# A change to a kernel

A Trainium2 kernel in raw Bass. Each change is traced through the code before it is run; then its result is given, and at the end why.

## The inputs

The reference program's inputs, by name, type and shape:

~~~text
x: float32 [4, 96, 96, 256]
L0_conv_w_init: float32 [1, 1, 256, 256]
L0_conv_b_init: float32 [256]
L0_conv_w_off: float32 [4, 3, 3, 64, 18]
L0_conv_b_off: float32 [4, 18]
L0_conv_w_dw: float32 [4, 3, 3, 1, 576]
L0_conv_b_dw: float32 [4, 576]
L0_conv_w_pw: float32 [4, 1, 1, 576, 64]
L0_conv_b_pw: float32 [4, 64]
L1_conv_W_in: float32 [1024, 256]
L1_conv_conv_w: float32 [512, 1, 4]
L1_conv_conv_b: float32 [512]
L1_conv_W_out: float32 [256, 512]
~~~

## The kernel

This version passes the check below. Parts that the changes do not touch are left out, as marked.

~~~python
from contextlib import ExitStack
import concourse.bass as bass
from concourse import mybir
F32 = mybir.dt.float32
I32 = mybir.dt.int32
ALU = mybir.AluOpType
ACT = mybir.ActivationFunctionType
AXIS = mybir.AxisListType
ds = bass.ds
B, H, W, C = 4, 96, 96, 256
P = 128
NPIX = H * W
ROWS = 4
BLK = ROWS * W
NBLK = H // ROWS
NPAIR = NBLK // 2
NTOT = B * NBLK
PT = BLK // P
CT = C // P
GROUPS = 4
CG = C // GROUPS
TAPS = 9
SLOTS = 2 * TAPS
KT = TAPS
WIN = (ROWS + 2) * W
TROW = 2 * CG
RUN = 2 * TROW
UNITS = CT * PT
BANKS = 3 * UNITS // 2
PHASES = CT * NBLK
SUMS = PHASES + CT
CHUNK = NPIX // PHASES
CROWS = CHUNK // W
XEDGE, YEDGE = float(W - 1), float(H - 1)
EXPAND = 512
MT = EXPAND // P
TAPS1 = 4
HALO = TAPS1 - 1
NORMS = B - 1
LOADS = 8
PART = NPIX // LOADS
QUARTERS = 4
QROWS = H // QUARTERS
XRUN = 3
XGROUPS = W // XRUN
STEPROWS = QROWS + 1
SLOTS_PAIR = 4
NAT = ((0, 5), (5, 5), (10, 4))
NATROWS = 14
AHEAD = (H - NATROWS) // 2
RING = 6
EPS = 1e-5
POOL_DMA = ("xin", "gat")
START = 2
SLOT = [[h * (TAPS - 1) + k if k < TAPS - 1 else 2 * (TAPS - 1) + h for k in range(TAPS)] for h in range(2)]
def bc(ap, shape):
    return ap.broadcast_to(shape)
def makers(nc, ctx, tag, sems):
    def sb(name, shape, dt=F32):
        return ctx.enter_context(nc.sbuf_tensor(tag + name, shape, dt))
    def ps(name, shape):
        return ctx.enter_context(nc.psum_tensor(tag + name, shape, F32))
    def sem(name):
        made = ctx.enter_context(nc.semaphore(tag + name))
        if not name.startswith(POOL_DMA):
            sems.append(made)
        return made
    return sb, ps, sem
STEPS = 6
def tiles_of(stats):
    return [part[:, t, :, :].rearrange("p n k -> p (n k)") for part in stats for t in range(part.shape[1])]
def vector_moments(dve, done, stats, mv, moments, s_moments):
    for t, tile in enumerate(tiles_of(stats)):
        a = dve.bn_aggr(mv[:, t, :], tile)
    done(a, 2)
    dve.tensor_copy(moments[:, :, 0], mv[:, :, 0])
    done(dve.tensor_tensor(moments[:, :, 1], mv[:, :, 0], mv[:, :, 0], ALU.mult), 3)
    dve.tensor_tensor(moments[:, :, 1], moments[:, :, 1], mv[:, :, 1], ALU.add).then_inc(s_moments, 1)
def vector_variance(dve, done, sums, gm, var, s_var):
    done(dve.tensor_copy(gm.rearrange("p c k -> p (c k)"), sums), 4)
    done(dve.tensor_tensor(var, gm[:, :, 0], gm[:, :, 0], ALU.mult), 5)
    dve.tensor_tensor(var, gm[:, :, 1], var, ALU.subtract).then_inc(s_var, 1)
def vector_coef(dve, done, std, gm, scale, shift, s_coef):
    done(dve.reciprocal(scale, std), 6)
    dve.scalar_tensor_tensor(out=shift, in0=gm[:, :, 0], scalar=-1.0, in1=scale,
                             op0=ALU.mult, op1=ALU.mult).then_inc(s_coef, 1)
def halves(table):
    return (table[W:, :].rearrange("(g n) c -> n g c", g=GROUPS)[:, :, 0:CG],
            table[:GROUPS * NPIX, :].rearrange("(g n) c -> n g c", g=GROUPS)[:, :, CG:TROW])
class Held:
    def __init__(self, nc, ctx):
        def sb(name, shape):
            return ctx.enter_context(nc.sbuf_tensor("held_" + name, shape, F32))
# ... lines 94 to 108 left out
        self.cw = sb("cw", [P, MT, TAPS1])
        self.cb = sb("cb", [P, MT])
        self.wo = sb("wo", [P, MT, C])
def phase_main(nc, d, held, y_t, tables, x1_t, out):
# ... lines 113 to 119 left out
    with ExitStack() as ctx:
# ... lines 121 to 154 left out
        LATE = (B - 2, B - 1)
# ... lines 156 to 165 left out
        PAIR = XRUN * GROUPS * TROW
# ... lines 167 to 197 left out
        po = ps("po", [P, 512])
# ... lines 199 to 227 left out
        s_yp = sem("yp")
# ... lines 229 to 238 left out
        s_u = sem("u")
        s_us = sem("us")
        s_yb = sem("yb")
        s_hal = sem("hal")
        s_ops = sem("ops")
        s_ob = sem("ob")
# ... lines 245 to 251 left out
        def once(name):
            return ctx.enter_context(nc.semaphore("a_" + name))
# ... lines 254 to 288 left out
        FOLDED = ((wpw, "w_pw"), (wdw, "w_dw"), (wpw8, "w_pw8"), (bdw, "b_dw"), (bpw, "b_pw"))
        CONSTS = ((held.gavg, "gavg"), (held.bcol, "b_init_col"), (held.wi, "w_init"), (held.brow, "b_init_row"))
        OFFSETS = ((held.woff, "w_off"), (held.boff, "b_off"), (held.ident, "ident"), (held.gridxy, "grid"),
                   (held.gbase, "gbase"))
        LAST = ((held.win, "w_in"), (held.cw, "conv_w"), (held.cb, "conv_b"), (held.wo, "w_out"))
        FIRST, SECOND = slice(0, CT), slice(CT, 2 * CT)
        OFF_AT, TURN_AT = 6, 8
        GATHERED = 16 * SLOTS
        def slot_of(r):
            return r % SLOTS_PAIR
        def stores_before(r):
            return sum(1 for k in range(r + 1, QROWS) if slot_of(k) == slot_of(r))
        TSTORES = 2 * CROWS
        def every_image(eng, image):
            image(0, True, False)
            eng.sem_inc(s_gate, 1)
            with eng.Fori(1, B - 1) as b:
                image(b, True, True)
            image(B - 1, False, True)
        def every_phase(eng, phase):
            phase(0, 0, True, False)
            eng.sem_inc(s_gate, 1)
            with eng.Fori(0, NBLK - 1) as i:
                phase(i, 1, False, False)
                phase(i + 1, 0, False, False)
            phase(NBLK - 1, 1, False, False)
        def first_image(eng, phase):
            last = (AHEAD - 1) // CT
            phase(0, 0, True, True)
            eng.sem_inc(s_gate, 1)
            with eng.Fori(0, last) as i:
                phase(i, 1, False, True)
                phase(i + 1, 0, False, True)
            phase(last, 1, False, False)
            with eng.Fori(last + 1, NBLK - 1) as i:
                phase(i, 0, False, False)
                phase(i, 1, False, False)
            phase(NBLK - 1, 0, False, False)
            phase(NBLK - 1, 1, False, False)
        def chunk_of(b, w):
            return PHASES * b + w, PHASES * (b - 1) + w
        def bank_of(g, q, c):
            k = 3 * (PT * g + q) + c
            return k % 2, k // 2
        block = ctx.enter_context(nc.Block())
        @block.sync
        def _(sp):
            for j in range(LOADS):
                part = slice(j * PART, (j + 1) * PART)
                sp.dma_start(whole[:, :, part], x_img[0, :, :, part]).then_inc(s_image[j], 16)
            for dst, name in OFFSETS:
                sp.dma_start(dst[:], d[name]).then_inc(s_offw, 16)
            for dst, name in FOLDED:
                sp.dma_start(dst, d[name]).then_inc(s_folded, 16)
            for s in sems:
                sp.sem_inc(s, START)
            sp.sem_inc(s_go, 1)
            for dst, name in LAST:
                sp.dma_start(dst[:], d[name]).then_inc(s_lastw, 16)
            sp.wait_ge(s_blank, 1)
            for b in range(B):
                for r in (0, H + 1):
                    sp.dma_start(y_rows[:, :, b, r * W:(r + 1) * W], zero).then_inc(s_border, 16)
            for k, table in enumerate(tables):
                cols = CG if k else TROW
                sp.dma_start(table[:W, 0:cols], zero[0:W, :, :].rearrange("p c n -> p (c n)")[:, 0:cols]
                             ).then_inc(s_border, 16)
            def store_pairs(r):
                sp.wait_ge(s_near, STEPROWS - r)
# ... lines 358 to 361 left out
                for a in range(QUARTERS):
# ... lines 363 to 366 left out
                    src = pairs[slot_of(r)][part].rearrange("p g j h c -> p g (j h c)")
                    sp.dma_start(dst, src).then_inc(s_pair_out[slot_of(r)], 16)
            def load_ring(k):
                if k >= RING:
                    sp.wait_ge(s_rung, k - RING + 1)
                sp.dma_start(ring[k % RING], x_img[1, :, :, k * BLK:(k + 1) * BLK]).then_inc(s_ring[k % RING], 16)
# ... lines 373 to 383 left out
            def load_window(b, i, w, ahead):
                sp.wait_ge(s_off, START + NBLK * b + i + 1)
                if isinstance(b, int) and b == 0:
                    sp.wait_ge(s_y0_out, START + (16 * w if ahead else 16 * AHEAD))
                if isinstance(i, int) and i == NBLK - 1:
                    last = b == B - 1
                    if not last:
                        sp.wait_ge(s_yt_out, START + 16 * (PHASES * b + (ROWS + 1 + CROWS - 1) // CROWS))
                    src = y_rows[:, :, 0:1, 0:WIN] if last else y_rows[:, :, ds(b + 1, 1), 0:WIN]
                else:
                    src = y_rows[:, :, ds(b, 1), ds((i + 1) * BLK, WIN)]
                sp.dma_start(ywin[:], src.rearrange("p c b n -> p c (b n)")).then_inc(s_ywin, 16)
            def store_x1(b, i, g, done):
                sp.wait_ge(s_res, START + done)
                sp.dma_start(x1_rows[:, g, ds(b, 1), ds(i * BLK, BLK)].rearrange("p b n -> p (b n)"), x1[:]
                             ).then_inc(s_x1_out, 16)
            def load_residual(b, i, g):
                sp.dma_start(xres[:], x_pad[g, :, ds(b * NPIX + i * BLK, BLK)]).then_inc(s_xres, 16)
            def image(b, after, before):
                def phase(i, g, first, ahead):
                    w = CT * i + g
                    a, c = chunk_of(b, w)
                    if ahead:
                        sp.wait_ge(s_x0n, START + w)
                        sp.dma_start(xr, x_rows[:, :, ds((NATROWS + 1) * W + w * CHUNK, CHUNK)]).then_inc(s_x0, 16)
                    if g == 0:
                        load_window(b, i, w, ahead)
                    if after:
                        sp.wait_ge(s_xna, START + a)
                        sp.dma_start(xa, x_rows[:, :, ds(W + (b + 1) * NPIX + w * CHUNK, CHUNK)]
                                     ).then_inc(s_xa, 16)
                    if before:
                        sp.wait_ge(s_ops, START + c)
                        sp.dma_start(xr, x1_rows[:, :, ds(b - 1, 1), ds(W + w * CHUNK, CHUNK)]
                                     .rearrange("p c b n -> p c (b n)")).then_inc(s_xr, 16)
                    if first:
                        sp.wait_ge(s_res, START + SUMS * b)
                    elif g:
                        store_x1(b, i, 0, SUMS * b + w)
                    else:
                        store_x1(b, i - 1, 1, SUMS * b + w)
                    load_residual(b, i, g)
                    if not before:
                        sp.wait_ge(s_taken, START + w)
                        for k, img in enumerate(LATE):
                            sp.dma_start(late[:, k, :, :], x_rows[:, :, ds(W + img * NPIX + w * CHUNK, CHUNK)]
                                         ).then_inc(s_late, 16)
                    if after:
                        sp.wait_ge(s_yp, START + a + 1)
                        for q in range(CROWS):
                            rows = ds((CROWS * w + q) * W, W)
                            src = yp[0:W, q, :].rearrange("p (g c) -> p g c", g=GROUPS)
                            for half in halves(tables[b + 1]):
                                sp.dma_start(half[rows, :, :], src).then_inc(s_table, 16)
                if before:
                    sp.wait_ge(s_yt_out, START + 16 * PHASES * b)
# ... lines 440 to 447 left out
            def with_peeled(eng, phase):
                phase(0, 0, True, False)
                eng.sem_inc(s_gate, 1)
                with eng.Fori(0, NBLK - 2) as i:
                    phase(i, 1, False, False)
                    phase(i + 1, 0, False, False)
                phase(NBLK - 2, 1, False, False)
                phase(NBLK - 1, 0, False, False)
                phase(NBLK - 1, 1, False, False)
# ... lines 457 to 499 left out
        def _(act):
            for dst, name in CONSTS:
                act.dma_start(dst[:], d[name]).then_inc(s_const, 16)
            def offsets(n):
                act.wait_ge(s_off, START + n + 1)
                act.wait_ge(s_oft, START + n)
                act.activation(offs[:], poff[:, 0:BLK], ACT.Identity, bias=held.boff[:, 0:1]).then_inc(s_offs, 1)
            def keep(n, g, q):
                for c in range(3):
                    bank, filled = bank_of(g, q, c)
                    act.wait_ge(s_tr[bank], START + BANKS * n + filled + 1)
                    act.activation(st[g][:, 3 * c:3 * c + 3, 2 * W + q * P:2 * W + (q + 1) * P],
                                   ptr[bank][:, 0:3 * P].rearrange("p (t n) -> p t n", t=3), ACT.Copy
                                   ).then_inc(s_tev[bank], 1)
            def next_halo(g, convs):
                act.wait_ge(s_cv, START + convs)
                act.activation(st[g][:, :, 0:2 * W], st[g][:, :, ROWS * W:WIN], ACT.Copy).then_inc(s_halo[g], 1)
            def normalise(dst, src, scales, shifts):
                for c in range(CT):
                    a = act.activation(dst[:, c, :], src[:, c, :], ACT.Identity,
                                       bias=shifts[:, c:c + 1], scale=scales[:, c:c + 1])
                return a
            def branches(c, m):
                act.wait_ge(s_xz, START + MT * c + m + 1)
                act.wait_ge(s_hal, START + c)
                act.wait_ge(s_yb, START + MT * c)
                act.activation(xb[:, m, HALO:], pxz[1 - m % 2][:, 0:CHUNK], ACT.Copy)
                act.activation(sz[:, m, :], pxz[1 - m % 2][:, 256:256 + CHUNK], ACT.Silu).then_inc(s_xb, 1)
            def nat_in(k):
                first, n = NAT[k]
                if k == 1:
                    act.wait_ge(s_nat_p, 1)
                normalise(nat_x[k], whole[:, :, first * W:(first + n) * W], held.coefs[:, 0, 0:CT],
                          held.coefs[:, 1, 0:CT]).then_inc(s_nat_x, 1)
# ... lines 534 to 560 left out
            def output(c, row):
                act.wait_ge(s_ops, START + c + 1)
                act.wait_ge(s_out, START + 16 * c)
                act.activation(ob[0:W, :, :], po[0:W, :].rearrange("p (q c) -> p q c", q=CROWS), ACT.Copy
                               ).then_inc(s_ob, 1)
                act.wait_ge(s_ob, START + c + 1)
                act.dma_start(out_rows[:, ds(row, CROWS), :], ob[0:W, :, :]).then_inc(s_out, 16)
            act.wait_ge(s_eps, 1)
            act.wait_ge(s_var0, 1)
            act.activation(std[:, FIRST], var[:, FIRST], ACT.Sqrt, bias=held.eps[:, 0:1]).then_inc(s_std0, 1)
            act.wait_ge(s_coef0, 1)
            act.wait_ge(s_const, 16 * len(CONSTS))
# ... lines 573 to 588 left out
            act.wait_ge(s_var0, 2)
            act.activation(std[:, SECOND], var[:, SECOND], ACT.Sqrt, bias=held.eps[:, 0:1]).then_inc(s_std0, 1)
            act.wait_ge(s_coef0, 2)
            act.wait_ge(s_lastw, 16 * len(LAST))
            def image(b, after, before):
                def phase(i, g, first, ahead):
                    n = NBLK * b + i
                    w = CT * i + g
                    a, c = chunk_of(b, w)
                    if ahead:
                        act.wait_ge(s_x0, START + 16 * (w + 1))
                        act.wait_ge(s_y0c, START + w)
                        normalise(xn, xr, held.coefs[:, 0, 0:CT], held.coefs[:, 1, 0:CT]).then_inc(s_x0n, 1)
                    if after:
                        act.wait_ge(s_xa, START + 16 * (a + 1))
                        act.wait_ge(s_yq, START + a)
                        if first and before:
                            act.wait_ge(s_coef, START + b)
                            act.wait_ge(s_shift, START + b - 1)
                        normalise(xna, xa, held.coefs[:, 0, CT:2 * CT], held.coefs[:, 1, CT:2 * CT]).then_inc(s_xna, 1)
                    act.wait_ge(s_halo[g], START + n)
                    keep(n, g, 0)
                    if before and not first:
                        output(c - 1, CROWS * (w - 1) + (b - 1) * H)
                    keep(n, g, 1)
                    if after:
                        act.wait_ge(s_yc, START + a + 1)
                        act.wait_ge(s_yt_out, START + 16 * a)
                        for m in range(CT):
                            e = act.activation(ych[:, m, :], pxz[0][:, m * 256:m * 256 + CHUNK], ACT.Identity,
                                               bias=held.bcol[:, m:m + 1])
                        e.then_inc(s_ych, 1)
                        act.wait_ge(s_ych, START + a + 1)
                        act.dma_start(y_rows[:, :, ds(b + 1, 1), ds(w * CHUNK + W, CHUNK)]
                                      .rearrange("p c b n -> p c (b n)"), ych[:]).then_inc(s_yt_out, 16)
                    if ahead:
                        act.wait_ge(s_y0c, START + w + 1)
                        act.wait_ge(s_y0_out, START + 16 * w)
                        for m in range(CT):
                            e = act.activation(ahead_y[:, m, :], pxz[1][:, m * 256:m * 256 + CHUNK], ACT.Identity,
                                               bias=held.bcol[:, m:m + 1])
                        e.then_inc(s_y0ch, 1)
                        act.wait_ge(s_y0ch, START + w + 1)
                        act.dma_start(y_rows[:, :, 0, ds(w * CHUNK + (NATROWS + 1) * W, CHUNK)], ahead_y
                                      ).then_inc(s_y0_out, 16)
                    if before:
                        act.wait_ge(s_xr, START + 16 * (c + 1))
                        act.wait_ge(s_xz, START + MT * c)
                        if first:
                            act.wait_ge(s_coef, START + b)
                        normalise(xn, xr, held.coefs[:, 0, 0:CT], held.coefs[:, 1, 0:CT]).then_inc(s_xn, 1)
                    keep(n, g, 2)
                    if g == 0:
                        offsets(n + 1)
                    if before:
                        for m in range(MT):
                            branches(c, m)
                        for m in range(MT):
                            act.wait_ge(s_u, START + MT * c + m + 1)
                            act.activation(u[:, m, :], u[:, m, :], ACT.Silu, bias=held.cb[:, m:m + 1]
                                           ).then_inc(s_us, 1)
                    if not first:
                        next_halo(1 - g, SUMS * b + w)
                (every_phase if before else first_image)(act, phase)
                if before:
                    output(PHASES * b - 1, b * H - CROWS)
                next_halo(1, SUMS * b + PHASES)
                act.wait_ge(s_var, START + b + 1)
                norms = slice(0, CT if before else NORMS * CT)
                act.activation(std[:, norms], var[:, norms], ACT.Sqrt, bias=held.eps[:, 0:1]).then_inc(s_std, 1)
            every_image(act, image)
            act.wait_ge(s_y0_out, START + 16 * AHEAD)
            act.wait_ge(s_yt_out, START + 16 * PHASES * (B - 1))
            act.wait_ge(s_out, START + 16 * PHASES * (B - 1))
        @block.tensor
        def _(pe):
            ORDER = [(0, 1), (0, 0), (0, 2), (1, 0), (1, 2), (2, 0), (2, 2), (1, 1), (2, 1)]
            def columns(rows, dx, base, n_rows):
                src = rows.rearrange("p (r w) -> p r w", w=W)[:, base:base + n_rows, :]
                if dx == 1:
                    return src, slice(0, W)
                if dx == 0:
                    return src[:, :, 0:W - 1], slice(1, W)
                return src[:, :, 1:W], slice(0, W - 1)
            def conv_offsets(n):
                pe.wait_ge(s_ywin, START + 16 * (n + 1))
                for g in range(CT):
                    pe.wait_ge(s_idx[g], START + n)
                for a, (dy, dx) in enumerate(ORDER):
                    for g in range(CT):
                        src, cols = columns(ywin[:, g, :], dx, dy, ROWS)
                        dst = poff[g * CG:(g + 1) * CG, 0:BLK].rearrange("p (r w) -> p r w", w=W)[:, :, cols]
                        mm = pe.matmul(dst, held.woff[:, g, 3 * dy + dx, :], src, start=a == 0, stop=a == TAPS - 1,
                                       skip_group_check=True)
                mm.then_inc(s_off, 1)
            def turn_offsets(n):
                pe.wait_ge(s_offs, START + n + 1)
                for q in range(PT):
                    mm = pe.transpose(poff[:, q * P:(q + 1) * P], offs[:, q * P:(q + 1) * P], held.ident[:])
                mm.then_inc(s_oft, 1)
            def turn_samples(n, g, q):
                pe.wait_ge(s_samp[g][q], START + n + 1)
                for c in range(3):
                    bank, filled = bank_of(g, q, c)
                    pe.wait_ge(s_tev[bank], START + BANKS * n + filled)
                    for j in range(3):
                        t = 2 * (3 * c + j)
                        mm = pe.transpose(ptr[bank][:, j * P:(j + 1) * P],
                                          samp[:, t:t + 2, :].rearrange("p s c -> p (s c)"), held.ident[:])
                    mm.then_inc(s_tr[bank], 1)
# ... lines 699 to 713 left out
            def make_y(a, c, before):
# ... lines 715 to 722 left out
                mm.then_inc(s_yc, 1)
                pe.wait_ge(s_yp, START + a)
                if before:
                    pe.wait_ge(s_ob, START + c)
                for q in range(CROWS):
                    for k in range(CT):
# ... lines 729 to 731 left out
            def y_ahead(w):
                pe.wait_ge(s_x0n, START + w + 1)
                pe.wait_ge(s_y0ch, START + w)
                for m in range(CT):
                    for k in range(CT):
                        mm = pe.matmul(pxz[1][:, m * 256:m * 256 + CHUNK], held.wi[:, k, m * P:(m + 1) * P],
                                       xn[:, k, :], start=k == 0, stop=k == CT - 1)
                mm.then_inc(s_y0c, 1)
            def branches(a, c, m, after):
                if m == 0:
                    pe.wait_ge(s_xn, START + c + 1)
                pe.wait_ge(s_xb, START + MT * c + max(0, m - 1))
                if m == 1 and after:
                    pe.wait_ge(s_ych, START + a + 1)
                for part in range(2):
                    for k in range(CT):
                        mm = pe.matmul(pxz[1 - m % 2][:, part * 256:part * 256 + CHUNK],
                                       held.win[:, k, part * EXPAND + m * P:part * EXPAND + (m + 1) * P],
                                       xn[:, k, :], start=k == 0, stop=k == CT - 1)
                mm.then_inc(s_xz, 1)
            def project(a, c, after):
                pe.wait_ge(s_yb, START + MT * (c + 1))
                if after:
                    pe.wait_ge(s_yp, START + a + 1)
                else:
                    pe.wait_ge(s_ob, START + c)
                for q in range(CROWS):
                    dst = po[0:W, q * C:(q + 1) * C]
# ... lines 760 to 762 left out
                    for k in range(CT):
                        mm = pe.matmul(dst[:, k * P:(k + 1) * P], xr[:, k, q * W:(q + 1) * W], held.ident[:],
                                       start=False, stop=True, skip_group_check=True)
                mm.then_inc(s_ops, 1)
            def group_sums(of, number, bank):
                pe.wait_ge(s_sums0, number)
                pe.matmul(bank[:, 0:2 * CT], held.gavg[:], moments[:, of, :].rearrange("p c k -> p (c k)"),
                          start=True, stop=True, skip_group_check=True).then_inc(s_gsum0, 1)
            def nat_product(k):
                n = NAT[k][1] * W
                pe.wait_ge(s_nat_x, k + 1)
                if k > 0:
                    pe.wait_ge(s_nat_y, k)
                for m in range(CT):
                    for c in range(CT):
                        mm = pe.matmul(pxz[m][:, 0:n], held.wi[:, c, m * P:(m + 1) * P], nat_x[k][:, c, :],
                                       start=c == 0, stop=c == CT - 1)
                mm.then_inc(s_nat_p, 1)
            def step_product(i):
                n = P if i else P - XGROUPS
                pe.wait_ge(s_xs, i + 1)
                if i > 1:
                    pe.wait_ge(s_near, i - 1)
                for j in range(XRUN):
                    for c in range(CT):
                        mm = pe.matmul(by_pixel[i % 2][j // 2][0:n, (j % 2) * C:(j % 2 + 1) * C],
                                       xs[i % 2][:, c, j * P:j * P + n], held.wi[:, c, :],
                                       start=c == 0, stop=c == CT - 1)
                mm.then_inc(s_pix, 1)
            def biases():
                pe.wait_ge(s_folded, 16 * len(FOLDED))
                pe.wait_ge(s_coef0, 1)
                for g in range(CT):
                    pe.matmul(pwt[:, g:g + 1], wpw8[:, g, :], bdw[:, g, KT - 1:KT], start=True, stop=False,
                              skip_group_check=True)
                    for h in range(2):
                        for j in range(4):
                            mm = pe.matmul(pwt[h * CG:(h + 1) * CG, g:g + 1], wpw[:, g, 4 * h + j, :],
                                           bdw[:, g, 4 * h + j:4 * h + j + 1], start=False, stop=j == 3,
                                           skip_group_check=True)
                mm.then_inc(s_bias, 1)
# ... lines 804 to 823 left out
            pe.wait_ge(s_lastw, 16 * len(LAST))
            def image(b, after, before):
                def phase(i, g, first, ahead):
                    n = NBLK * b + i
                    w = CT * i + g
                    a, c = chunk_of(b, w)
                    turn_samples(n, g, 0)
                    if before and not first:
                        project(a - 1, c - 1, after)
                    turn_samples(n, g, 1)
                    if after:
                        make_y(a, c, before)
                    if ahead:
                        y_ahead(w)
                    turn_samples(n, g, 2)
                    if g == 0:
                        conv_offsets(n + 1)
                    if before:
                        branches(a, c, 0, after)
                        branches(a, c, 1, after)
                    if g == 0:
                        turn_offsets(n + 1)
                    if before:
                        branches(a, c, 2, after)
                        branches(a, c, 3, after)
                    pe.wait_ge(s_zero[g], START + b + 1)
                    pe.wait_ge(s_halo[g], START + n)
                    for k in range(1, 3):
                        bank, filled = bank_of(g, PT - 1, k)
                        pe.wait_ge(s_tev[bank], START + BANKS * n + filled + 1)
                    conv(g, ORDER, ROWS, SUMS * b + w)
# ... lines 855 to 869 left out
        def _(dve):
# ... lines 871 to 876 left out
            def chain(of, number, bank):
                def done(ins, step):
                    ins.then_inc(s_chain0, 1)
                    dve.wait_ge(s_chain0, (number - 1) * STEPS + step)
                vector_moments(dve, done, [stats0[:, of, :, :]], mv[:, of, :], moments[:, of, :], s_sums0)
                dve.wait_ge(s_gsum0, number)
                vector_variance(dve, done, bank[:, 0:2 * CT], gm[:, of, :], var[:, of], s_var0)
                dve.wait_ge(s_std0, number)
                vector_coef(dve, done, std[:, of], gm[:, of, :], held.coefs[:, 0, of], held.coefs[:, 1, of], s_coef0)
            def sums(of, k, tile):
                for c in range(CT):
                    a = dve.bn_stats(stats0[:, of.start + c, k, :], tile[:, c, :])
                return a
            def evict(i):
# ... lines 891 to 902 left out
                dve.tensor_tensor(dst[:, :, 2, :], banks[1][0:n, 0:C].rearrange("p (g c) -> p g c", g=GROUPS),
                                  brow, ALU.add).then_inc(s_near, 1)
            def fold(k):
                g, j = k % CT, KT - 1 - k // CT
                if j == KT - 1:
                    dve.tensor_tensor(held.wf8[:, g, :, :], bc(wdw[:, g, j, :].unsqueeze(2), [P, TAPS, P]),
                                      bc(wpw8[:, g, :].unsqueeze(1), [P, TAPS, P]), ALU.mult).then_inc(s_fold, 1)
                else:
                    dve.tensor_tensor(held.wf[:, g, j, :, :], bc(wdw[:, g, j, :].unsqueeze(2), [P, TAPS, CG]),
                                      bc(wpw[:, g, j, :].unsqueeze(1), [P, TAPS, CG]), ALU.mult).then_inc(s_fold, 1)
            LINKS = 9
            TURNS = 2
            def indices(n, g):
                def done(ins, step):
                    ins.then_inc(s_chain, 1)
                    dve.wait_ge(s_chain, START + (CT * n + g) * LINKS + step)
                dve.wait_ge(s_oft, START + n + 1)
                off = poff[:, 0:PT * P].rearrange("p (q o) -> p q o", o=P)[:, :, g * CG:g * CG + 2 * SLOTS]
                off = off.rearrange("p q (x t) -> p q x t", x=2)
                dve.tensor_tensor(loc[:, :, 0, :], held.gridxy[:, :, 0, :], off[:, :, 0, :], ALU.add)
                done(dve.scalar_tensor_tensor(out=loc[:, :, 1, :], in0=held.gridxy[:, :, 1, :], scalar=grow[:, 0:1],
                                              in1=off[:, :, 1, :], op0=ALU.add, op1=ALU.add), 1)
                done(dve.tensor_scalar(loc[:], loc[:], 0.0, XEDGE, ALU.max, ALU.min), 2)
                done(dve.tensor_copy(ri[:], loc[:]), 3)
                done(dve.tensor_copy(rf[:], ri[:]), 4)
                done(dve.tensor_tensor(f1[:], rf[:], loc[:], ALU.is_gt), 5)
                done(dve.tensor_tensor(f0[:], rf[:], f1[:], ALU.subtract), 6)
                done(dve.tensor_scalar(f1[:], f0[:], 1.0, XEDGE, ALU.add, ALU.min), 7)
                dve.tensor_tensor(w2[:, :, :, :, 0], f1[:], loc[:], ALU.subtract)
                dve.tensor_tensor(w2[:, :, :, :, 1], loc[:], f0[:], ALU.subtract)
                done(dve.tensor_scalar(f0[:], f0[:], XEDGE - 1.0, None, ALU.min), 8)
                for side in range(2):
                    dve.tensor_tensor(wt[g][:, :, :, side, :],
                                      bc(w2[:, :, 0, :, side].unsqueeze(3), [P, PT, SLOTS, 2]),
                                      w2[:, :, 1, :, :], ALU.mult)
                done(dve.scalar_tensor_tensor(out=rf[:, :, 0, :], in0=f0[:, :, 1, :], scalar=float(W),
                                              in1=f0[:, :, 0, :], op0=ALU.mult, op1=ALU.add), 9)
                dve.tensor_tensor(idx[g][:], rf[:, :, 0, :], held.gbase[:, g, :, :], ALU.add).then_inc(s_idx[g], 1)
                dve.wait_ge(s_idx[g], START + n + 1)
            def next_block(n):
                def done(ins, step):
                    ins.then_inc(s_turn, 1)
                    dve.wait_ge(s_turn, START + n * TURNS + step)
                done(dve.tensor_scalar(grow[:], grow[:], float(ROWS), None, ALU.add), 1)
                done(dve.scalar_tensor_tensor(out=grow[:], in0=grow[:], scalar=float(H), in1=grow[:],
                                              op0=ALU.is_lt, op1=ALU.mult), 2)
            def interpolate(n, g, q):
                u_ = PT * g + q
                v = corners[q].rearrange("p t (k c) -> p (t k) c", k=4)
                dve.wait_ge(s_gat[g][q], GATHERED * (n + 1))
                dve.tensor_tensor(v, v, bc(wt[g][:, q, :, :, :].rearrange("p t x y -> p (t x y)").unsqueeze(2),
                                           [P, 4 * SLOTS, CG]), ALU.mult).then_inc(s_mix, 1)
                dve.wait_ge(s_mix, START + UNITS * n + u_ + 1)
                k = 3 * u_ - 1
                dve.wait_ge(s_tr[k % 2], START + BANKS * n + k // 2 + 1)
                dve.tensor_reduce(samp[:], corners[q].rearrange("p t (k c) -> p t c k", k=4), AXIS.X, ALU.add
                                  ).then_inc(s_samp[g][q], 1)
            def residual(g, slot, number):
                dve.wait_ge(s_cv, START + number + 1)
                dve.wait_ge(s_xres, START + 16 * (number + 1))
                dve.wait_ge(s_x1_out, START + 16 * number)
                dve.wait_ge(s_stat, START + number)
                dve.scalar_tensor_tensor(out=x1[:], in0=pcv[:, 0:BLK], scalar=held.bout[:, g:g + 1],
                                         in1=xres[:], op0=ALU.add, op1=ALU.add).then_inc(s_res, 1)
                dve.wait_ge(s_res, START + number + 1)
                dve.sem_inc(s_gate, 1)
                dve.bn_stats(stats[:, g, ds(slot, 1), :].rearrange("p n k -> p (n k)"), x1[:, 0:W])
                dve.bn_stats(stats[:, g, ds(slot + 1, 1), :].rearrange("p n k -> p (n k)"), x1[:, W:BLK]
                             ).then_inc(s_stat, 1)
            def last_row(g, number):
                dve.wait_ge(s_cv, START + number + 1)
                dve.wait_ge(s_xres, START + 16 * (number + 1))
                dve.wait_ge(s_x1_out, START + 16 * number)
                dve.wait_ge(s_stat, START + number)
                dve.scalar_tensor_tensor(out=x1[:, 0:W], in0=pcv[:, 0:W], scalar=held.bout[:, g:g + 1],
                                         in1=xres[:, 0:W], op0=ALU.add, op1=ALU.add).then_inc(s_res, 1)
                dve.memset(st[g][:, :, 0:2 * W], 0.0).then_inc(s_zero[g], 1)
                dve.wait_ge(s_res, START + number + 1)
                dve.bn_stats(stats[:, g, 0, :], x1[:, 0:W]).then_inc(s_stat, 1)
                dve.wait_ge(s_stat, START + number + 1)
            def taps(c, ms):
                for j in reversed(range(TAPS1)):
                    for m in ms:
                        src = xb[:, m, j:j + CHUNK]
                        if j == HALO:
                            dve.wait_ge(s_xb, START + MT * c + m + 1)
                            dve.wait_ge(s_ops, START + c)
                            dve.tensor_scalar(u[:, m, :], src, held.cw[:, m, j:j + 1], None, ALU.mult
                                              ).then_inc(s_tap, 1)
                        else:
                            before_it = HALO * ms[0] + 2 * (HALO - 1 - j) + m % 2 + 1
                            dve.wait_ge(s_tap, START + HALO * MT * c + before_it)
                            dve.scalar_tensor_tensor(out=u[:, m, :], in0=src, scalar=held.cw[:, m, j:j + 1],
                                                     in1=u[:, m, :], op0=ALU.mult, op1=ALU.add
                                                     ).then_inc(s_tap if j else s_u, 1)
            def gate(c):
                for m in range(MT):
                    dve.wait_ge(s_us, START + MT * c + m + 1)
                    dve.scalar_tensor_tensor(out=u[:, m, :], in0=u[:, m, :], scalar=4.0,
                                             in1=sz[:, m, :], op0=ALU.mult, op1=ALU.mult).then_inc(s_yb, 1)
            for k in range(NBLK):
                if k % (NBLK // LOADS) == 0:
                    dve.wait_ge(s_image[k // (NBLK // LOADS)], 16)
                a = sums(FIRST, k, whole[:, :, k * BLK:(k + 1) * BLK])
            a.then_inc(s_chain0, 1)
            dve.wait_ge(s_chain0, 1)
            chain(FIRST, 1, pwt)
            dve.wait_ge(s_const, 16 * len(CONSTS))
            folds = iter(range(CT * KT))
            for i in range(STEPROWS):
                evict(i)
                if i == 0:
                    dve.wait_ge(s_folded, 16 * len(FOLDED))
                if i == 4:
                    dve.wait_ge(s_bias, 1)
                    dve.tensor_tensor(held.bout[:], pwt[:, 0:CT], bpw, ALU.add).then_inc(s_bout, 1)
                    dve.wait_ge(s_bout, 1)
                if i in (TURN_AT + 1, TURN_AT + 3):
                    dve.wait_ge(s_go, START + 1)
                    dve.wait_ge(s_set, START + 1)
                    dve.wait_ge(s_offw, 16 * len(OFFSETS))
# ... lines 1024 to 1045 left out
            for g in range(CT):
                dve.memset(st[g][:, :, 0:2 * W], 0.0).then_inc(s_zero[g], 1)
            def image(b, after, before):
                def phase(i, g, first, ahead):
                    n = NBLK * b + i
                    w = CT * i + g
                    a, c = chunk_of(b, w)
                    if not first:
                        interpolate(n, g, 0)
                    interpolate(n, g, 1)
                    interpolate(n, g, 2)
                    if not first:
                        residual(1 - g, 2 * (i if g else i - 1), SUMS * b + w - 1)
                    if after:
                        dve.wait_ge(s_yq, START + a + 1)
                        dve.wait_ge(s_table, START + 16 * TSTORES * a)
                        dve.tensor_tensor(yp[0:W, :, :], po[0:W, :].rearrange("p (q c) -> p q c", q=CROWS),
                                          bc(held.brow[0:W, :].unsqueeze(1), [W, CROWS, C]), ALU.add).then_inc(s_yp, 1)
                    if not before:
                        dve.wait_ge(s_late, START + 16 * len(LATE) * (w + 1))
                        dve.sem_inc(s_gate, 1)
                        for k in range(len(LATE)):
                            for t in range(CT):
                                e = dve.bn_stats(late_stats[k][:, t, ds(w, 1), :].rearrange("p n k -> p (n k)"),
                                                 late[:, k, t, :])
                        e.then_inc(s_taken, 1)
                    if before:
                        taps(c, (0, 1))
                        taps(c, (2, 3))
                        dve.wait_ge(s_u, START + MT * (c + 1))
                        dve.tensor_copy(xb[:, :, 0:HALO], xb[:, :, CHUNK:CHUNK + HALO]).then_inc(s_hal, 1)
                        gate(c)
                    indices(n + 1, g)
                    if g:
                        next_block(n + 1)
                (every_phase if before else first_image)(dve, phase)
                if after:
                    interpolate(NBLK * (b + 1), 0, 0)
                residual(1, 2 * (NBLK - 1), SUMS * b + PHASES - 1)
                for g in range(CT):
                    last_row(g, SUMS * b + PHASES + g)
                def done(ins, step):
                    ins.then_inc(s_step, 1)
                    dve.wait_ge(s_step, START + b * (STEPS - 1) + step - 1)
                dve.sem_inc(s_gate, 1)
                if before:
                    norms = slice(0, CT)
                    vector_moments(dve, done, [stats[:]], mv[:, norms, :], moments[:, norms, :], s_moments)
                else:
                    norms = slice(0, NORMS * CT)
                    dve.wait_ge(s_taken, START + PHASES)
                    dve.sem_inc(s_gate, 1)
                    vector_moments(dve, done, [stats[:]] + late_stats, mv[:], moments[:], s_moments)
                dve.wait_ge(s_gsum, START + b + 1)
                vector_variance(dve, done, pcv[:, 0:2 * norms.stop], gm[:, norms, :], var[:, norms], s_var)
                dve.wait_ge(s_std, START + b + 1)
                if before:
                    dve.wait_ge(s_xn, START + PHASES * b)
                if after:
                    dve.wait_ge(s_xna, START + PHASES * (b + 1))
                vector_coef(dve, done, std[:, norms], gm[:, norms, :], held.coefs[:, 0, norms],
                            held.coefs[:, 1, norms], s_coef)
# ... lines 1108 to 1115 left out
def phase_last(nc, held, x1_t, out):
    x1_rows = x1_t.rearrange("c p b n -> b p c n")[B - 1]
    out_rows = out[B - 1].rearrange("(k r) w c -> k (r w) c", r=ROWS)
    XSLOTS = 4
    sems = []
    with ExitStack() as ctx:
# ... lines 1122 to 1141 left out
        s_u = sem("u")
        s_us = sem("us")
        s_hal = sem("hal")
        s_yb = sem("yb")
        s_ops = sem("ops")
        s_ob = sem("ob")
        s_out = [sem(f"out{s}") for s in range(2)]
        def every_block(eng, step):
            with eng.Fori(0, NBLK // XSLOTS - 1) as q:
                for j in range(XSLOTS):
                    step(q, j, XSLOTS)
            for j in range(XSLOTS):
                step(NBLK // XSLOTS - 1, j, XSLOTS - 1 - j)
        block = ctx.enter_context(nc.Block())
        @block.sync
        def _(sp):
            for s in sems:
                sp.sem_inc(s, START)
            sp.sem_inc(s_go, 1)
            with sp.Fori(0, NPAIR) as t:
                for s in range(2):
                    sp.wait_ge(s_ob, START + 2 * t + s + 1)
                    sp.dma_start(out_rows[ds(2 * t + s, 1), :, :].rearrange("a (q p) c -> p (a q) c", p=P),
                                 ob[s][:]).then_inc(s_out[s], 16)
            for s in range(2):
                sp.wait_ge(s_out[s], START + 16 * NPAIR)
        @block.gpsimd
        def _(pool):
            pool.wait_ge(s_go, START + 1)
            def load(t, j):
                pool.dma_start(xin[j][:], x1_rows[:, :, ds(t * BLK + W, BLK)]).then_inc(s_xin[j], 16)
            for j in range(XSLOTS):
                load(j, j)
            with pool.Fori(1, NBLK // XSLOTS) as q:
                for j in range(XSLOTS):
                    pool.wait_ge(s_ops, START + XSLOTS * (q - 1) + j + 1)
                    load(XSLOTS * q + j, j)
        @block.scalar
        def _(act):
            act.wait_ge(s_go, START + 1)
            def normalise(q, j):
                act.wait_ge(s_xin[j], 16 * (q + 1))
                for c in range(CT):
                    a = act.activation(xn[j % 2][:, c, :], xin[j][:, c, :], ACT.Identity,
                                       bias=held.coefs[:, 1, c:c + 1], scale=held.coefs[:, 0, c:c + 1])
                a.then_inc(s_xn, 1)
            def conv_branch(t, s):
                for m in range(MT):
                    act.wait_ge(s_xps, START + MT * t + m + 1)
                    act.activation(xb[s][:, m, HALO:], psx[:, m, 0:BLK], ACT.Copy).then_inc(s_xb, 1)
            def gate_branch(t, s):
                for m in range(MT):
                    act.wait_ge(s_zps, START + MT * t + m + 1)
                    act.activation(sz[s][:, m, :], psz[:, m % 2, 0:BLK], ACT.Silu).then_inc(s_sz, 1)
            normalise(0, 0)
            normalise(0, 1)
            conv_branch(0, 0)
            gate_branch(0, 0)
            def step(q, j, left):
                t, s = XSLOTS * q + j, j % 2
                for m in range(MT):
                    act.wait_ge(s_u, START + MT * t + m + 1)
                    act.activation(us[s][:, m, :], u[s][:, m, :], ACT.Silu, bias=held.cb[:, m:m + 1]
                                   ).then_inc(s_us, 1)
                if left > 0:
                    act.wait_ge(s_hal, START + t)
# ... lines 1208 to 1211 left out
                if left > 0:
                    act.wait_ge(s_yb, START + MT * t)
                    gate_branch(t + 1, 1 - s)
                act.wait_ge(s_ops, START + t + 1)
                act.wait_ge(s_out[s], START + 16 * (2 * q + j // 2))
                act.activation(ob[s][:, 0:2, :], pso[:, 0, :].rearrange("p (q c) -> p q c", q=2), ACT.Copy)
                act.activation(ob[s][:, 2, :], pso[:, 1, 0:C], ACT.Copy).then_inc(s_ob, 1)
            every_block(act, step)
        @block.tensor
        def _(pe):
# ... lines 1222 to 1238 left out
            def step(q, j, left):
# ... lines 1240 to 1242 left out
                pe.wait_ge(s_yb, START + MT * (t + 1))
                pe.wait_ge(s_ob, START + t)
                for k in range(PT):
                    dst = pso[:, k // 2, (k % 2) * C:(k % 2 + 1) * C]
# ... lines 1247 to 1249 left out
                    for c in range(CT):
                        mm = pe.matmul(dst[:, c * P:(c + 1) * P], xin[j][:, c, k * P:(k + 1) * P], held.ident[:],
                                       start=False, stop=True, skip_group_check=True)
                mm.then_inc(s_ops, 1)
            project_in(0, 0, first=True)
            every_block(pe, step)
        @block.vector
        def _(dve):
            dve.wait_ge(s_go, START + 1)
            dve.memset(xb[0][:, :, 0:HALO], 0.0)
            def step(q, j, left):
                t, s = XSLOTS * q + j, j % 2
                for tap in reversed(range(TAPS1)):
                    for m in range(MT):
# ... lines 1264 to 1268 left out
                        else:
                            dve.wait_ge(s_tap, START + t * MT * HALO + (HALO - 1 - tap) * MT + m + 1)
                            dve.scalar_tensor_tensor(out=u[s][:, m, :], in0=src, scalar=held.cw[:, m, tap:tap + 1],
                                                     in1=u[s][:, m, :], op0=ALU.mult, op1=ALU.add
                                                     ).then_inc(s_tap if tap else s_u, 1)
                dve.tensor_copy(xb[1 - s][:, :, 0:HALO], xb[s][:, :, BLK:BLK + HALO]).then_inc(s_hal, 1)
                dve.wait_ge(s_ops, START + t - 1)
                for m in range(MT):
                    dve.wait_ge(s_us, START + MT * t + m + 1)
                    dve.wait_ge(s_sz, START + MT * t + m + 1)
                    dve.scalar_tensor_tensor(out=yb[s][:, m, :], in0=us[s][:, m, :], scalar=4.0,
# ... lines 1280 to 1282 left out
SCRATCH = {
# ... lines 1284 to 1287 left out
def build(nc, d, out):
    y_t, *tables, x1_t = (nc.dram_tensor(n, shape, F32, kind="Internal").ap() for n, shape in SCRATCH.items())
    with ExitStack() as ctx:
        held = Held(nc, ctx)
        phase_main(nc, d, held, y_t, tables, x1_t, out)
        phase_last(nc, held, x1_t, out)
# ... lines 1294 to 1297 left out
    def by_part(m, tiles):
        return m.reshape((tiles, P) + m.shape[1:]).swapaxes(0, 1)
    def by_slot(m):
        r = np.zeros((CT, SLOTS) + m.shape[2:], f32)
        for g in range(CT):
            for h in range(2):
                for k in range(TAPS):
                    r[g, SLOT[h][k]] = m[2 * g + h, k]
        return r
    def by_tile(m):
        r = by_slot(m)
        r = r.reshape((CT, KT, P) + r.shape[3:])
        return np.moveaxis(r, 2, 0)
# ... lines 1311 to 1355 left out
def kernel(**inputs):
    import concourse.bacc as bacc
    from concourse.bass_utils import run_bass_kernel_spmd
    nc = bacc.Bacc("TRN2", target_bir_lowering=False, num_devices=1)
    arrays = layouts(inputs)
    d = {n: nc.dram_tensor(n, a.shape, F32, kind="ExternalInput").ap() for n, a in arrays.items()}
    out = nc.dram_tensor("out", [B, H, W, C], F32, kind="ExternalOutput").ap()
    build(nc, d, out)
    r = run_bass_kernel_spmd(nc, [arrays], core_ids=[0])
    return r.results[0]["out"]
~~~

## The check

Each version is built for the chip and then run in the instruction-level simulator with its race detector on. The run must end, and the outputs must be finite and agree with the reference within bounds. A version can fail by a data race, a semaphore race, a deadlock, NaN or inf, wrong values, a read of memory that it has not written, or a refusal by the build. The simulator fills memory that was never written with NaN and refuses most reads of bytes that still belong to an earlier tile.

## Change 1, to the kernel above

~~~diff
--- before.py
+++ after.py
@@ -327,6 +327,8 @@
             phase(NBLK - 1, 1, False, False)
         def chunk_of(b, w):
             return PHASES * b + w, PHASES * (b - 1) + w
+        def tap_sum(m):
+            return po[:, m % 2 * 256:m % 2 * 256 + CHUNK]
         def bank_of(g, q, c):
             k = 3 * (PT * g + q) + c
             return k % 2, k // 2
@@ -644,8 +646,9 @@
                         for m in range(MT):
                             branches(c, m)
                         for m in range(MT):
-                            act.wait_ge(s_u, START + MT * c + m + 1)
-                            act.activation(u[:, m, :], u[:, m, :], ACT.Silu, bias=held.cb[:, m:m + 1]
+                            act.wait_ge(s_u, START + MT * c + m // 2 * 2 + 2)
+                            act.wait_ge(s_ops, START + c)
+                            act.activation(u[:, m, :], tap_sum(m), ACT.Silu, bias=held.cb[:, m:m + 1]
                                            ).then_inc(s_us, 1)
                     if not first:
                         next_halo(1 - g, SUMS * b + w)
@@ -986,14 +989,17 @@
                         src = xb[:, m, j:j + CHUNK]
                         if j == HALO:
                             dve.wait_ge(s_xb, START + MT * c + m + 1)
-                            dve.wait_ge(s_ops, START + c)
-                            dve.tensor_scalar(u[:, m, :], src, held.cw[:, m, j:j + 1], None, ALU.mult
+                            if m < 2:
+                                dve.wait_ge(s_ob, START + c)
+                            else:
+                                dve.wait_ge(s_us, START + MT * c + 2)
+                            dve.tensor_scalar(tap_sum(m), src, held.cw[:, m, j:j + 1], None, ALU.mult
                                               ).then_inc(s_tap, 1)
                         else:
                             before_it = HALO * ms[0] + 2 * (HALO - 1 - j) + m % 2 + 1
                             dve.wait_ge(s_tap, START + HALO * MT * c + before_it)
-                            dve.scalar_tensor_tensor(out=u[:, m, :], in0=src, scalar=held.cw[:, m, j:j + 1],
-                                                     in1=u[:, m, :], op0=ALU.mult, op1=ALU.add
+                            dve.scalar_tensor_tensor(out=tap_sum(m), in0=src, scalar=held.cw[:, m, j:j + 1],
+                                                     in1=tap_sum(m), op0=ALU.mult, op1=ALU.add
                                                      ).then_inc(s_tap if j else s_u, 1)
             def gate(c):
                 for m in range(MT):
@@ -1070,14 +1076,17 @@
                                                  late[:, k, t, :])
                         e.then_inc(s_taken, 1)
                     if before:
+                        if after:
+                            dve.wait_ge(s_yp, START + a + 1)
                         taps(c, (0, 1))
+                    indices(n + 1, g)
+                    if g:
+                        next_block(n + 1)
+                    if before:
                         taps(c, (2, 3))
                         dve.wait_ge(s_u, START + MT * (c + 1))
                         dve.tensor_copy(xb[:, :, 0:HALO], xb[:, :, CHUNK:CHUNK + HALO]).then_inc(s_hal, 1)
                         gate(c)
-                    indices(n + 1, g)
-                    if g:
-                        next_block(n + 1)
                 (every_phase if before else first_image)(dve, phase)
                 if after:
                     interpolate(NBLK * (b + 1), 0, 0)
~~~

### Trace

1. Diff, hunk by hunk.
- `tap_sum(m)` is a view of `po` at columns `m % 2 * 256`, `CHUNK` wide.
- The scalar engine's Silu loop now reads `tap_sum(m)` instead of `u`, waits for `s_u` by pairs, and gains a wait on `s_ops`.
- `taps` accumulates in `tap_sum(m)`. Its `s_ops` wait becomes `s_ob` for m < 2 and `s_us` otherwise.
- The vector `phase` gains a wait on `s_yp`, and `indices`/`next_block` move between the two `taps` calls.

2. Shapes and operands. PHASES = 2*24 = 48, CHUNK = 9216/48 = 192, CROWS = 2. `po = ps("po", [P, 512])` is 2 KiB per partition, one bank. The views are columns 0..191 and 256..447, inside it. `tap_sum` is called only from blocks traced after `po` exists. The tensor_scalar reads `xb` (SBUF) and writes fp32 PSUM. The scalar_tensor_tensor has `in0` in SBUF, `in1` in PSUM and a [P,1] scalar in SBUF. The Trainium skill's PSUM page allows VectorE one tensor input from PSUM and 4-byte writes, so each operand is legal. The Silu reads fp32 PSUM, also legal. In each chunk a view is first written by the j = 3 tensor_scalar on all 128 partitions, so partitions 96..127, which the matmuls of `project` and `make_y` leave alone, hold data before any Silu read.

3. Can the two halves of the one bank collide between ACT and DVE? The Trainium skill says collisions are per bank and quadrant, whatever the columns. Take c = 0, with values counted above START. `taps(0, (0,1))` ends with two j = 0 instructions raising `s_u` to 1, then 2. ACT for m = 0 waits `m // 2 * 2 + 2` = 2, and the same for m = 1, so both DVE streams are finished. For m = 2 and m = 3 the wait is 4. In the other direction, DVE's m = 2 and m = 3 starts wait `s_us` at `MT * c + 2`, raised by Silu 0 and 1 on completion. In between, DVE runs `indices`, which reads `poff` and does not touch `po`. At c = 50 the numbers are 202 and 204 for `s_u`, and 202 for `s_us`. During Silu 2 and 3 DVE copies in `xb` and runs `gate` on `u` and `sz`, all SBUF. The pair waits close this.

4. Can PE write `po` while taps or Silu use it? In the phases there are two writers, `project` and `make_y` (its matmul lines are left out, its `s_yp` and `s_ob` waits are shown). With `after` and `before`, phase w runs `project(a-1, c-1)`, then ACT `output(c-1)`, then `make_y` behind `s_yp` >= a and `s_ob` >= c, then the DVE eviction into `yp`. The new `dve.wait_ge(s_yp, START + a + 1)` puts that eviction's completion before the first tap. The next PE write is `project(a, c)`, behind `pe.wait_ge(s_yb, START + MT * (c + 1))`. `s_yb` reaches that only after all four gate instructions, each behind its `s_us`, so every Silu read has finished.

5. The last image, b = 3, has no `make_y` and no `s_yp` wait. Phase w = 1 has c = 97: `project(96)` raises `s_ops` to 97, `output(96)` reads `po` and raises `s_ob` to 97, and `taps(97)` waits `s_ob` >= 97. So PE's write and ACT's read both precede the taps. For w = 0, c = 96, the value needed is `output(95)`, issued at the end of image 2 by `output(PHASES * b - 1, ...)`. The PE side of that last projection lies in lines left out; ACT's unchanged `s_ops` wait in `output` already depends on it. At b = 1, w = 0, c = 0, the wait is met at START, and `make_y` a = 48 waits `s_yp` >= 48 for the last eviction of image 0.

6. The removed wait `dve.wait_ge(s_ops, START + c)` kept `u` from being overwritten while `project(c-1)` read it. Who now writes `u` first? ACT's Silu, which carries `act.wait_ge(s_ops, START + c)`. DVE's gate writes of c-1 are ordered as well: ACT's `branches(c, m)` waited `s_yb` >= `MT * c`. Then `gate(c)` reads behind `s_us`. Nothing is uncovered.

7. Same-engine hazards on DVE, since the Trainium skill says queue order does not make a read after a write safe. For pair (0,1), j = 3 raises `s_tap` to 1 and 2. j = 2 waits 1 and 2, and raises it to 3 and 4. j = 1 waits 3 and 4, and raises it to 5 and 6. j = 0 waits 5 and 6, and raises `s_u`. Pair (2,3) starts at base `HALO * 2` = 6. `indices` does not touch `s_tap`. Rewriting a view for m = 2 after m = 0 is ordered through `s_u`, Silu and `s_us`. Rewriting it for chunk c+1 is ordered through `s_yb`, `project`, `s_ops`, `output` and `s_ob`.

8. Does the moved `indices` break data? It writes `wt[g]` and `idx[g]` after `interpolate(n, g, 2)`, just as before, and image 0 already runs it with no taps ahead. Its internal `s_chain` steps and final `s_idx` wait travel with it. `next_block` follows it, so `grow` is read before it is changed. The gather code on the Pool side is left out; the `s_idx` value it can see still means the same index table.

9. Does it deadlock? In a g = 0 phase `indices(n + 1, 0)` waits `s_oft` >= n + 2, from `turn_offsets(n + 1)`, which PE issues after `branches` 0 and 1. Those need `s_xn`, `s_xb` >= `MT * c` and perhaps `s_ych`, all from ACT work preceding its Silu loop. `turn_offsets` needs `s_offs` from `offsets(n + 1)`, issued by ACT before its `branches`. PE's `branches` 2 and 3 need only `s_xb` from ACT. ACT's four `branches` need PE, plus `s_hal` and `s_yb` of chunk c-1, finished in the previous phase. ACT's Silu 0 needs `s_u` from the first pair, which DVE issues before `indices`. DVE then needs `s_us` + 2, then ACT needs `s_u` + 4, then the gate runs. In g = 1 `s_oft` was already raised. The new `s_ob` wait needs `output(c-1)`, which ACT issues before `keep(n, g, 1)` from gates of the previous phase. No edge points back, so there is no cycle.

10. Are there semaphore or written-bit problems? `s_ob`, `s_us`, `s_u` and `s_yp` each keep one incrementing engine after SP's `START` and rise monotonically; DVE becomes another waiter on `s_ob` and `s_yp`. The written bits ignore VectorE writes, per the Trainium skill, so a tap sum lying in `po` changes no bit for the next projection. The first projection matmul's flags are in lines left out; stale data lay there before too, from `make_y` or an earlier projection.

11. The `xb` halo: the copy still waits `s_u` >= `MT * (c + 1)` before overwriting columns 0..2, and ACT's next write waits `s_hal`. Its later position delays ACT only in the following phase.

12. Weighing: no fault was found in the printed lines. The riskiest access is the vector engine's first tap write into the bank shared with `make_y`, `project` and `output`. It is closed by `dve.wait_ge(s_yp, START + a + 1)` and `dve.wait_ge(s_ob, START + c)` on entry, and by `project`'s `s_yb` wait on exit. The version is expected to pass, with residual doubt about the omitted Pool and PE lines.

Verdict before the run: it passes the check (chance of passing: 88 in 100).

### Result

The version passed the check. It also gave the right result on a Trainium2 chip.

## Why change 1 passed

A near version failed with a data race:

~~~text
RaceCondition: Single-core race (core 0)
WRITE(b_po) without proper synchronization with prior op READ(b_po) which is DVE instruction #1692, but this WRITE is only synchronized with DVE instructions through #1691.
Prior Instruction I-9511 : DVE TensorTensor wait:S[b_table]>=R[DVE_tmp_9508] out=[dt.float32@b_yp_set:[[512, 96], [1, 512]]] in=[dt.float32@b_po_set:[[512, 96], [1, 512]], dt.float32@held_brow_set:[[256, 96], [0, 2], [1, 256]]] op=AluOpType.add  update:S[b_yp]++1
[cut]
~~~

From that version to this one:

~~~diff
--- before.py
+++ after.py
@@ -647,5 +647,5 @@
                             branches(c, m)
                         for m in range(MT):
-                            act.wait_ge(s_u, START + MT * c + m + 1)
+                            act.wait_ge(s_u, START + MT * c + m // 2 * 2 + 2)
                             act.wait_ge(s_ops, START + c)
                             act.activation(u[:, m, :], tap_sum(m), ACT.Silu, bias=held.cb[:, m:m + 1]
@@ -993,5 +993,5 @@
                                 dve.wait_ge(s_ob, START + c)
                             else:
-                                dve.wait_ge(s_us, START + MT * c + m - 1)
+                                dve.wait_ge(s_us, START + MT * c + 2)
                             dve.tensor_scalar(tap_sum(m), src, held.cw[:, m, j:j + 1], None, ALU.mult
                                               ).then_inc(s_tap, 1)
@@ -1077,4 +1077,6 @@
                         e.then_inc(s_taken, 1)
                     if before:
+                        if after:
+                            dve.wait_ge(s_yp, START + a + 1)
                         taps(c, (0, 1))
                     indices(n + 1, g)
~~~

The easiest place to break is the one-bank `po`. Before the change DVE only read it, evicting `make_y`'s product into `yp`, and PE's next write in `project` waited `s_yp` at `START + a + 1`. Now DVE's own next write, the first `tap_sum(m)` tensor_scalar, comes straight after that eviction when `before` and `after` both hold.

Program order alone does not satisfy the checker. The near version's message names the prior read exactly: I-9511, the DVE TensorTensor into `yp` that raises `b_yp`, which is instruction #1692, while the write is ordered only through #1691. The writer is not named; likely it is the first tap, since the printed PE waits in `make_y` and `project` cover the eviction. The wait that both versions have there, `dve.wait_ge(s_ob, START + c)`, orders ACT's copy in `output` and not this read; the other two lines that differ order ACT's Silu against DVE's taps, and not this read either.

The added `dve.wait_ge(s_yp, START + a + 1)`, before `taps(c, (0, 1))`, waits for the eviction's own increment. The deciding rule, that a later DVE write must be synchronized with a DVE read of the same bytes, comes from the message. The Trainium skill's VectorE page measures stale same-engine read-after-write, not this write-after-read, so harm on a chip without the wait is not shown. Here the result itself reports a correct run on a chip.

The trace in hindsight. The forecast was right. Step 4 decided it: it stated that the new `s_yp` wait puts the eviction's completion before the first tap, the very ordering whose lack the near version's message reports. The recounts hold: 202 and 204 for `s_u` at c = 50, 97 for `s_ops` at w = 1 of the last image, and `s_tap` base 6 for the second pair. Steps 4, 5, 8 and 10 touched left-out lines (`make_y`, the last projection of an image, the gather, the projection's flags) and said so. The pass settles those doubts for the checker, and the correct chip run agrees with it.

To carry over. When scratch results move into a PSUM bank that the same VectorE queue has just read for another purpose, check that a wait, such as one on that read's own increment, or an explicit drain orders the read before the first new write; a wait on another engine's copy from the bank does not cover it unless that engine had itself waited for the read before the copy.
